# A change to a kernel

A Trainium2 kernel in raw Bass. Each change is traced through the code before it is run; then its result is given, and at the end why.

## The inputs

From the reference program:

~~~python
kernel_name = 'mk_adaln_d2_jaxref_r8_0219d5'
~~~

The reference program's inputs, by name, type and shape:

~~~text
L0_attn_x: float32 [8, 512, 128]
L0_attn_norm1_g: float32 [128]
L0_attn_norm1_b: float32 [128]
L0_attn_qkv_w: float32 [384, 128]
L0_attn_proj_w: float32 [128, 128]
L0_attn_proj_b: float32 [128]
L0_attn_norm2_g: float32 [128]
L0_attn_norm2_b: float32 [128]
L0_attn_fc1_w: float32 [512, 128]
L0_attn_fc1_b: float32 [512]
L0_attn_fc2_w: float32 [128, 512]
L0_attn_fc2_b: float32 [128]
L0_ffn_Wg: float32 [8, 128, 512]
L0_ffn_Wu: float32 [8, 128, 512]
L0_ffn_Wd: float32 [8, 512, 128]
L0_c: float32 [8, 128]
L0_wmod: float32 [128, 768]
L1_attn_Wqkv: float32 [128, 384]
L1_attn_Wout: float32 [128, 128]
L1_attn_head_scales: float32 [8]
L1_attn_head_dirs: float32 [8, 3]
L1_ffn_Wq: float32 [16, 64, 128]
L1_ffn_Wk: float32 [16, 64, 128]
L1_ffn_Wv: float32 [8, 64, 128]
L1_ffn_Ws: float32 [16, 8, 128]
L1_ffn_Wd: float32 [16, 8, 128]
L1_ffn_Wo: float32 [8, 128, 64]
L1_c: float32 [8, 128]
L1_wmod: float32 [128, 768]
~~~

## The kernel

This version passes the check below. Parts that the changes do not touch are left out, as marked.

~~~python
from contextlib import ExitStack
import concourse.bass as bass
from concourse import mybir
F32 = mybir.dt.float32
F32R = mybir.dt.float32r
BF16 = mybir.dt.bfloat16
ALU = mybir.AluOpType
ACT = mybir.ActivationFunctionType
X_AXIS = mybir.AxisListType.X
P = 128
NB = 8
T = 512
NT = T // P
H0, D0 = 16, 8
NJ = 4
NE = 8
H1, D1 = 8, 16
HS, DS = 16, 64
NP = HS // 2
VW = DS + 1
# ... lines 21 to 30 stand in the diff
BIG = 3.0e38
MASKED = -1.0e30
SA0, CA0, GA0, SB0, CB0, GB0, SA1, CA1, GA1, SB1, CB1, GB1 = range(12)
LNS = 6
N1, N2 = NT * H1, NT * HS
A1 = 7
E1 = A1 + N1 + 3
MARKS = {"load": 1, "attn0": 24, "moe_in": 3, "experts": NE * NJ, "attn1": E1 + 6, "gates": 13,
# ... lines 39 to 45 stand in the diff
    return n - by_vector(n, by_v)
def by_vector(n, by_v):
    return sum(m < n for m in by_v)
def head_steps():
    steps = [("queries", 0), ("queries", 1)]
    for m in range(N2):
# ... lines 52 to 83 stand in the diff
def weight(name, m):
    return HEAD1_SHARE if name == "attn1" and A1 < m <= E1 else FINISH_SHARE if name == "finish" else 1
def mark_of(k):
    return k + 1 if k < BEGIN else k + 1 - BEGIN if k < FINISH_AT else (k - FINISH_AT) // 2 + 1 if k < CLOSE_AT else k + 1 - CLOSE_AT
def step_of(k):
    return (*HEAD_STEPS[k], TURN[k]) if 0 <= k < len(HEAD_STEPS) else ("rest", 0, 0)
def build(nc, a, row_table, out):
    ctx = ExitStack()
    with ctx:
        def sb(name, shape, dt=F32):
            return ctx.enter_context(nc.sbuf_tensor(name, shape, dt))
        def sem(name, per=0):
            s = ctx.enter_context(nc.semaphore(name))
            return s, per
# ... lines 98 to 102 left out
        head_of16 = sb("head_of16", [P, H1])
# ... lines 104 to 114 left out
        Wd = sb("Wd", [P, 2, NJ, P])
        W1 = sb("W1", [P, 3 * P])
        Wout = sb("Wout", [P, P])
        WqT = sb("WqT", [P, HS * DS])
# ... lines 119 to 125 stand in the diff
        rows1b = sb("rows1b", [P, P])
        HQ = HS // NQ
        xin = sb("xin", [P, NT, P])
# ... lines 129 to 183 left out
        eq = part(1024, [2 * NT * HS, NE])
        cand = part(2048, [2 * NT * HS, NE])
        oh1 = part(3072, [2 * NT * HS, NE])
        oh2 = part(4096, [2 * NT * HS, NE])
        top = sb("top", [P, 2, 2 * NT * HS])
        pick = sb("pick", [P, 2 * NT * HS])
        sigd = sb("sigd", [P, 2, NT * HS])
# ... lines 191 to 197 stand in the diff
        keys = sb("keys", [P, HS, T], F32R)
        q_high = sb("q_high", [P, 3, HS // 2, P], F32R)
        q_low = sb("q_low", [P, 3, HS // 2, P], F32R)
# ... lines 201 to 214 stand in the diff
            return t[:, :].rearrange("p (i c) -> p i c", i=NT)
        def wait(eng, s, b, k):
            number, offset = b
            k += offset * s[1]
            if not (isinstance(number, int) and number * s[1] + k <= 0):
                eng.wait_ge(s[0], number * s[1] + k)
        small_in = sem("small_in")
        raw_in = sem("raw_in")
        const_g = sem("const_g")
        const_v = sem("const_v")
        setup_pe = sem("setup_pe")
        setup_v = sem("setup_v")
# ... lines 227 to 229 left out
        rows1b_in = sem("rows1b_in", 16)
        table_out = sem("table_out")
        experts_in = [sem("experts_even", 48 * NE // 2), sem("experts_odd", 48 * NE // 2)]
# ... lines 233 to 258 left out
        fc1_ps = sem("fc1_ps", NJ)
        hid_r = sem("hid_r", NJ)
# ... lines 261 to 266 left out
        gu_g = sem("gu_g", NE * NJ)
        gu_u = sem("gu_u", NE * NJ)
        silu_r = sem("silu_r", NE * NJ)
        act_r = sem("act_r", NE * NJ)
        down_ps = sem("down_ps", NE * NJ)
# ... lines 272 to 300 left out
        masko_r = sem("masko_r", 1)
        pv_ps = sem("pv_ps", NT)
        pv_r = sem("pv_r", NT)
        vprod_r = sem("vprod_r", by_pool(NQ * NT, VALUES_V))
        vprod_v = sem("vprod_v", len(VALUES_V))
        vals_r = sem("vals_r", NQ * NT)
        k_ps = sem("k_ps", NP)
        kh_r = sem("kh_r", HS)
        ks_r = sem("ks_r", NP)
# ... lines 310 to 330 stand in the diff
        raw_qkv = part(0, [3, P])
        raw_proj = part(384, [P])
# ... lines 333 to 337 left out
        raw_wo = part(4096, [4, P])
# ... lines 339 to 360 left out
        turns = ([(raw_qkv[:, i, :], qkvT[:, i * P:(i + 1) * P]) for i in range(3)]
                 + [(raw_proj, projT[:, :])]
                 + [(raw_fc1[:, i, :], fc1T[:, i * P:(i + 1) * P]) for i in range(4)]
                 + [(raw_fc2[:, i, :], fc2T[:, i, :]) for i in range(4)]
# ... lines 365 to 371 stand in the diff
        def schedule(stages, work):
            running = {}
            def marks_of(parts):
                return [(name, b, m) for name, b, *some in parts for m in (some[0] if some else range(1, MARKS[name] + 1))]
# ... lines 376 to 394 left out
        def program(eng, stages):
            def of(names, b, offset=0):
                return [(name, (b, offset)) for name in names]
            def after_heads(b, offset=0):
                return [("finish", (b, offset)), ("values", (b, offset + 1), range(1, CLOSE_BEHIND + 1)), ("close", (b, offset)),
                        ("values", (b, offset + 1), range(CLOSE_BEHIND + 1, BEGIN_BEHIND + 1)), ("begin", (b, offset + 1)),
                        ("values", (b, offset + 1), range(BEGIN_BEHIND + 1, MARKS["values"] + 1))]
            schedule(stages, [(of(FRONT_A, 0), []), (of(("experts",), 0), []),
                              (of(FRONT_B, 0), []), (of(FRONT_A, 1) + of(("experts",), 1), of(("values", "begin"), 0))])
            second = eng.alloc_register("second")
            with eng.Fori(1, NB - 1) as b:
                schedule(stages, [(of(("heads",), b, -1), of(FRONT_B, b) + of(FRONT_A, b, 1))])
                eng.reg_mov(second, b)
                c = eng.snap(second, min_val=1, max_val=NB - 2)
                schedule(stages, [(of(("experts",), c, 1), after_heads(c, -1))])
            last = NB - 1
            schedule(stages, [(of(("heads",), last - 1), of(FRONT_B, last)),
                              (after_heads(last, -1), []), (of(("heads", "finish", "close"), last), [])])
        def queries_of(bank_k, odd):
            return bank_k[DS * odd:DS * odd + DS, :].rearrange("p (a t) -> p a t", a=4)
        def own_half(part, j, odd):
            return part[DS * odd:DS * odd + DS, j % 3, :, :].rearrange("p (a o) t -> p a o t", o=2)[:, :, odd, :]
        def other_half(part, j, odd):
            return part[DS - DS * odd:2 * DS - DS * odd, j % 3, :, :].rearrange("p (a o) t -> p a o t", o=2)[:, :, odd, :]
        def value_piece(n):
            i, q = n // NQ, n % NQ
# ... lines 421 to 431 stand in the diff
                             (3, a["L0_attn_norm2_b"]), (8, a["L0_attn_fc2_b"])):
                sp.dma_start(col_rows[row:row + 1, :], src.rearrange("(o p) -> o p", o=1)).then_inc(small_in[0], 16)
            sp.dma_start(col_rows[4:8, :], a["L0_attn_fc1_b"].rearrange("(j p) -> j p", p=P)).then_inc(small_in[0], 16)
            for i in range(NT):
                sp.dma_start(proj_b_row[:, i, :], a["L0_attn_proj_b"].rearrange("(o p) -> o p", o=1)).then_inc(small_in[0], 16)
            sp.dma_start(crow[0], a["L0_c"]).then_inc(small_in[0], 16)
            sp.dma_start(crow[1], a["L1_c"]).then_inc(small_in[0], 16)
            sp.dma_start(scales, a["L1_attn_head_scales"].rearrange("(o h) -> o h", o=1)).then_inc(small_in[0], 16)
            sp.wait_ge(const_g[0], 3)
            sp.dma_start(dirs.rearrange("o (h d) -> o h d", h=H1)[:, :, 0:3],
                         a["L1_attn_head_dirs"].rearrange("(o h) d -> o h d", o=1)).then_inc(small_in[0], 16)
            sp.dma_start(wmod[0], a["L0_wmod"]).then_inc(small_in[0], 16)
            sp.dma_start(wmod[1], a["L1_wmod"]).then_inc(small_in[0], 16)
            sp.wait_ge(setup_done[0], 1)
            sp.dma_start(row_table, rtab.rearrange("b m c -> b (m c)")).then_inc(table_out[0], 16)
            def expert(b, e):
                wait(sp, down_ps, b, NJ * (e - 1) if e >= 2 else 0)
                sp.dma_start(Wg[:, e % 2, :], a["L0_ffn_Wg"][e, :, :]).then_inc(experts_in[e % 2][0], 16)
                sp.dma_start(Wu[:, e % 2, :], a["L0_ffn_Wu"][e, :, :]).then_inc(experts_in[e % 2][0], 16)
                sp.dma_start(Wd[:, e % 2, :, :], a["L0_ffn_Wd"][e, :, :].rearrange("(j p) c -> p j c", p=P)).then_inc(experts_in[e % 2][0], 16)
            def experts(b):
# ... lines 453 to 456 left out
            def load(b):
                wait(sp, x3_r, b, 0)
                sp.dma_start(xin[:, :, :], a["L0_attn_x"][bass.ds(b[0] + b[1], 1), :, :].rearrange("o (i p) c -> p (o i) c", p=P)).then_inc(x_in[0], 16)
                if isinstance(b[0], int) and sum(b) == 0:
                    sp.wait_ge(table_out[0], 16)
                sp.dma_start(rows0[:, :, :].rearrange("p m c -> p (m c)"), row_table[bass.ds(b[0] + b[1], 1), 0:3 * P].to_broadcast([P, 3 * P])).then_inc(x_in[0], 16)
                wait(sp, WoutG_r, b, 0)
                sp.dma_start(rows1a[:, :], row_table[bass.ds(b[0] + b[1], 1), 3 * P:4 * P].to_broadcast([P, P])).then_inc(rows1a_in[0], 16)
                expert(b, 0)
# ... lines 466 to 481 stand in the diff
            g.memset(ident[:, :], 0.0)
            g.memset(dirs, 0.0)
# ... lines 484 to 486 left out
            g.memset(head_of16[:, :], 1.0)
# ... lines 488 to 493 left out
            g.memset(nmax[:, :], 0.0).then_inc(const_g[0], 3)
# ... lines 495 to 516 left out
            def attn0(b):
# ... lines 518 to 523 left out
                g.tensor_tensor(x2g, x2[:, :, :], rows0[:, 2:3, :].to_broadcast([P, NT, P]), ALU.mult).then_inc(x2g_r[0], 1)
                wait(g, x2g_r, b, 1)
                wait(g, x_in, b, 32)
                g.tensor_tensor(xg[:, :, :], x2g, xin[:, :, :], ALU.add).then_inc(xg_r[0], 1)
# ... lines 528 to 531 left out
            def attn1(b):
# ... lines 533 to 536 left out
                for h in range(H1 // 2, H1):
                    g.tensor_tensor(k1z[:, h, :], k1T, head_of16[:, h:h + 1].to_broadcast([P, T]), ALU.mult).then_inc(k1z_r[1][0], 1)
                wait(g, rows1a_in, b, 16)
                wait(g, out1_ps, b, 0)
                g.tensor_tensor(WoutG[:, :], Wout[:, :], rows1a[:, :], ALU.mult).then_inc(WoutG_r[0], 1)
# ... lines 542 to 544 left out
            def gates(b):
                yield 2
                for r in range(2):
                    wait(g, topk_v, b, 2 + 5 * r)
                    g.tensor_tensor(cand, eq, first_wins[:, :].unsqueeze(1).to_broadcast([P, 2 * NT * HS, NE]), ALU.mult).then_inc(topk_g[0], 1)
# ... lines 550 to 558 left out
                g.tensor_tensor(w1, o1h, sig[:, 0, :].unsqueeze(2).to_broadcast([P, half, NE]), ALU.mult).then_inc(mix_g[0], 1)
                g.tensor_tensor(w2, o2h, sig[:, 1, :].unsqueeze(2).to_broadcast([P, half, NE]), ALU.mult).then_inc(mix_g[0], 1)
                wait(g, mix_g, b, 2)
                g.tensor_tensor(mixf, w1, w2, ALU.add).then_inc(mix_g[0], 1)
# ... lines 563 to 569 stand in the diff
                        if n >= NPROD:
                            wait(g, vals_r, b, n - NPROD + 1)
# ... lines 572 to 601 stand in the diff
                for i in range(src_tiles):
                    last = pe.transpose(dst[:, i * P:(i + 1) * P], src(i), ident[:, :])
                return last
# ... lines 605 to 630 left out
            def ln_turn(b, n, dst):
                wait(pe, ln_n, b, n + 1)
                transposes(dst, lambda i: nrm[:, i, :]).then_inc(ln_T[0], 1)
# ... lines 634 to 690 left out
            def experts(b):
# ... lines 692 to 782 left out
            def values(b):
                wait(pe, pT_r, b, 0)
                wait(pe, oa_r, b, 0)
                for n in range(NQ * NT):
                    if n == 0:
                        for i in range(2):
                            pe.matmul((TB, OB)[i][:, :], hdT[:, i * P:(i + 1) * P], WvT[:, :], start=True, stop=True).then_inc(pv_ps[0], 1)
                    if n % NQ == 0 and n // NQ in (1, 2):
# ... lines 791 to 796 stand in the diff
                        if p < 2:
                            wait(pe, hdB_r, b, 1)
# ... lines 799 to 801 left out
                        pe.matmul((TB, OB)[p % 2][:, :], WkT[:, p * P:(p + 1) * P], hdB[:, :], start=True, stop=True).then_inc(k_ps[0], 1)
# ... lines 803 to 806 left out
            def heads(b):
                wait(pe, ks_r, b, NP)
                yield from steps(b, BEGIN, FINISH_AT)
            def finish(b):
                yield from steps(b, FINISH_AT, CLOSE_AT)
            def close(b):
                yield from steps(b, CLOSE_AT, len(HEAD_STEPS) + 1)
            def steps(b, first, end):
                for k in range(first, end):
# ... lines 816 to 824 stand in the diff
                        last.then_inc(s_ps[0], 1)
                    if kind == "head":
# ... lines 827 to 829 left out
                        if h2 == 0:
                            wait(pe, q_both, b, j + 1)
# ... lines 832 to 847 stand in the diff
                    kind, m, turn = step_of(k - 3)
                    if kind == "head":
                        i, h = m // HS, m % HS
                        if m == 0:
                            wait(pe, vals_r, b, NQ * NT)
                        if h % GROUP == 0 and m >= GROUP:
                            wait(pe, oa_r, b, m // GROUP)
# ... lines 855 to 865 left out
        def _(s):
# ... lines 867 to 873 left out
            s.dma_start(raw_wo.rearrange("p i (a d) -> p (i a) d", a=2), a["L1_ffn_Wo"].rearrange("e f d -> f e d")).then_inc(raw_in[0], 16)
# ... lines 875 to 882 left out
            def ln_out(b, n, dst, src, scale, bias):
                wait(s, ln_T, b, n)
                s.activation(dst, src, ACT.Identity, scale=scale, bias=bias).then_inc(ln_evac[0], 1)
            def attn0(b):
# ... lines 887 to 891 left out
                for k in range(2):
                    wait(s, emin_r, b, 2 + k)
                    s.activation(kexp[:, 2 * k:2 * k + 2, :], kmin[:, 2 * k:2 * k + 2, :], ACT.Exp).then_inc(eexp_r[0], 1)
                    s.activation(v0[:, 2 * k:2 * k + 2, 0:P], (F2, F3)[k][:, :].rearrange("p (i c) -> p i c", i=2)[:, :, P:2 * P], ACT.Copy).then_inc(v0_r[0], 1)
                yield 11
                wait(s, att0_T, b, 1)
                s.activation(attT[:, :], F1[:, :], ACT.Copy).then_inc(attT0_r[0], 1)
# ... lines 899 to 911 left out
            def experts(b):
# ... lines 913 to 919 left out
            def attn1(b):
# ... lines 921 to 924 left out
                s.activation(q1T[:, :], F0[:, :], ACT.Copy).then_inc(q1_r[0], 1)
                wait(s, qkv1_ps, b, 3)
                s.activation(v1[:, :, :, 0:D1], F3[:, :].rearrange("p (i h d) -> p i h d", i=NT, h=H1), ACT.Copy).then_inc(v1_r[0], 1)
                wait(s, k1_r, b, 1)
                for h in range(H1 // 2):
                    s.activation(k1z[:, h, :], k1T, ACT.Copy, scale=head_of16[:, h:h + 1]).then_inc(k1z_r[0][0], 1)
                yield A1
                for n in range(N1 + 2):
                    if n >= 2:
# ... lines 934 to 936 left out
                        s.activation(p1T[:, m % 2, 0:w], F3[:, 0:w], ACT.Copy).then_inc(p1T_r[0], 1)
# ... lines 938 to 946 left out
                s.activation(attT[:, :], F0[:, :], ACT.Copy).then_inc(attT1_r[0], 1)
# ... lines 948 to 962 left out
            def values(b):
                wait(s, vals_r, b, 0)
                for n in range(NQ * NT):
                    if n == 0 or n % NQ == NQ // 2:
                        for i in (0, 1) if n == 0 else (n // NQ + 1,) if 1 <= n // NQ < NT - 1 else ():
                            wait(s, pv_ps, b, i + 1)
                            if i >= 2:
                                wait(s, vals_r, b, NQ * (i - 1))
                            s.activation(pv[:, i % 2, :], (TB, OB, S0, S1)[i][:, :], ACT.Copy).then_inc(pv_r[0], 1)
                    if n % 4 == 3:
                        p = n // 4
                        wait(s, k_ps, b, p + 1)
                        for odd in range(2):
                            r = DS * odd
                            s.activation(keys[r:r + DS, 2 * p + odd, :], (TB, OB)[p % 2][r:r + DS, :], ACT.Copy).then_inc(kh_r[0], 1)
# ... lines 978 to 986 stand in the diff
                    yield n + 1
            def begin(b):
                yield from steps(b, 0, BEGIN)
            def heads(b):
                yield from steps(b, BEGIN, FINISH_AT)
            def finish(b):
                yield from steps(b, FINISH_AT, CLOSE_AT)
            def close(b):
                yield from steps(b, CLOSE_AT, len(HEAD_STEPS) + 1)
            def steps(b, first, end):
                for k in range(first, end):
                    kind, m, _ = step_of(k - 4)
# ... lines 999 to 1007 stand in the diff
                        s.activation(prT[:, m % 2, :], TB[:, :], ACT.Copy).then_inc(pT_r[0], 1)
                    kind, x, _ = step_of(k - 2)
                    if kind == "queries":
                        wait(s, ql_r, b, x + 1)
                        for part in (q_high, q_low):
                            for odd in range(2):
                                last = s.activation(other_half(part, x, odd), own_half(part, x, odd), ACT.Copy)
                        last.then_inc(q_both[0], 1)
                    kind, x, turn = step_of(k)
                    bank_k = (S0, S1)[turn % 2]
                    if kind == "queries":
                        wait(s, s_ps, b, turn)
                        for odd in range(2):
                            last = s.activation(own_half(q_high, x, odd), queries_of(bank_k, odd), ACT.Copy)
                        last.then_inc(s_out[0], 1)
                    if kind == "head":
                        wait(s, nmax_r, b, x + 1)
                        if x >= 2:
                            wait(s, p_T, b, x - 1)
# ... lines 1027 to 1037 stand in the diff
                     "values": values, "begin": begin,
                        "heads": heads, "finish": finish, "close": close})
        @block.vector
        def _(v):
# ... lines 1042 to 1045 left out
            v.tensor_tensor(sdirs.rearrange("o (h d) -> o h d", h=H1), dirs.rearrange("o (h d) -> o h d", h=H1),
                            scales.unsqueeze(2).to_broadcast([1, H1, D1]), ALU.mult).then_inc(const_v[0], 3)
# ... lines 1048 to 1052 left out
            for l in range(2):
                last = v.tensor_tensor(csil[l], crow[l], crec[l], ALU.mult)
            last.then_inc(const_v[0], 2)
            for n in range((NTURN + 3) // 4):
                part = turns[4 * n:4 * n + 4]
                v.wait_ge(setup_pe[0], n + 1)
                for i, (_, dst) in enumerate(part):
# ... lines 1060 to 1065 stand in the diff
            n = (NTURN + 3) // 4
            v.wait_ge(setup_pe[0], n + 1)
            v.tensor_copy(stage[:, 6, 0:2 * NB], bank[2][:, 0:2 * NB])
            v.tensor_copy(cols[:, :], bank[2][:, 2 * NB:2 * NB + 9])
            v.wait_ge(const_g[0], 12)
            v.tensor_tensor(bias_m, bank[3][:, 0:P], block16, ALU.mult).then_inc(setup_v[0], 1)
            v.wait_ge(setup_v[0], n + 1)
            v.scalar_tensor_tensor(out=bias_m, in0=ident[:, :], scalar=D1 ** -0.5, in1=bias_m, op0=ALU.mult, op1=ALU.add).then_inc(setup_v[0], 1)
# ... lines 1074 to 1077 left out
            def floor_gate(g, s, w, k):
                v.tensor_scalar(s, g, 0.0, 2.0, ALU.is_ge, ALU.mult).then_inc(setup_v[0], 1)
                v.wait_ge(setup_v[0], k + 1)
                v.tensor_scalar(s, s, -1.0, None, ALU.add).then_inc(setup_v[0], 1)
                v.wait_ge(setup_v[0], k + 2)
                v.tensor_tensor(w, g, s, ALU.mult).then_inc(setup_v[0], 1)
# ... lines 1084 to 1086 left out
                v.tensor_tensor(g, w, s, ALU.mult).then_inc(setup_v[0], 1)
# ... lines 1088 to 1103 left out
            def stats_of(b, n, src):
# ... lines 1105 to 1113 left out
                v.tensor_scalar(vareps[:, :], mv[:, :, 1], EPS_LN, None, ALU.add).then_inc(ln_eps[0], 1)
# ... lines 1115 to 1191 left out
            def experts(b):
# ... lines 1193 to 1199 left out
            def attn1(b):
# ... lines 1201 to 1214 left out
                for n in range(N1 + 3):
# ... lines 1216 to 1219 left out
                    if n < N1:
# ... lines 1221 to 1224 left out
                        v.tensor_reduce(nmax1[:, n % 2:n % 2 + 1], (F0, F2)[n % 2][:, 0:w], X_AXIS, ALU.max, negate=True).then_inc(nmax1_r[0], 1)
# ... lines 1226 to 1229 left out
                v.reciprocal(rden1[:, :, :], o1[:, :, :, D1]).then_inc(rden1_r[0], 1)
                wait(v, rden1_r, b, 1)
                v.tensor_tensor(att[:, :, :].rearrange("p i (h d) -> p i h d", h=H1), o1[:, :, :, 0:D1],
                                rden1[:, :, :].unsqueeze(3).to_broadcast([P, NT, H1, D1]), ALU.mult).then_inc(att1_r[0], 1)
# ... lines 1234 to 1236 left out
                v.tensor_tensor(x5[:, :, :], tiles(F2), x4[:, :, :], ALU.add).then_inc(x5_r[0], 1)
# ... lines 1238 to 1242 left out
            def gates(b):
# ... lines 1244 to 1249 left out
                v.tensor_reduce(top[:, 0, :], g, X_AXIS, ALU.max).then_inc(topk_v[0], 1)
                for r in range(2):
# ... lines 1252 to 1259 left out
                    v.tensor_reduce(pick[:, :], cand, X_AXIS, ALU.max).then_inc(topk_v[0], 1)
# ... lines 1261 to 1264 left out
                    if r == 0:
                        wait(v, topk_v, b, 4)
                        v.scalar_tensor_tensor(out=g, in0=oh1, scalar=-BIG, in1=g, op0=ALU.mult, op1=ALU.add).then_inc(topk_v[0], 1)
                        yield 6
                        wait(v, topk_v, b, 5)
                        v.tensor_reduce(top[:, 1, :], g, X_AXIS, ALU.max).then_inc(topk_v[0], 1)
                        yield 7
                wait(v, sig_e, b, 1)
                v.tensor_scalar(sigd[:, :, :], sigd[:, :, :], 1.0, None, ALU.add).then_inc(sig_v[0], 1)
                wait(v, sig_v, b, 1)
# ... lines 1275 to 1286 stand in the diff
                        if n >= NPROD:
                            wait(v, vals_r, b, n - NPROD + 1)
                        v.tensor_tensor(*value_piece(n), ALU.mult).then_inc(vprod_v[0], 1)
                    if n >= 1:
                        m = n - 1
                        i, q = m // NQ, m % NQ
                        if m not in values_v(b):
                            wait(v, vprod_r, b, by_pool(m + 1, values_v(b)))
                        else:
                            wait(v, vprod_v, b, by_vector(m + 1, values_v(b)))
                        v.tensor_reduce(vals[:, i, HQ * q:HQ * q + HQ, 0:DS], prod[:, m % NPROD, :].rearrange("p (h d e) -> p h d e", h=HQ, e=NE), X_AXIS, ALU.add).then_inc(vals_r[0], 1)
                    if n % 4 == 3:
                        p = n // 4
                        for odd in range(2):
                            r = DS * odd
                            wait(v, kh_r, b, 2 * p + odd + 1)
                            last = v.tensor_tensor(keys[DS - r:2 * DS - r, 2 * p + odd, :], (TB, OB)[p % 2][r:r + DS, :], keys[r:r + DS, 2 * p + odd, :], ALU.subtract)
                        last.then_inc(ks_r[0], 1)
                    yield n + 1
# ... lines 1306 to 1312 stand in the diff
                yield from steps(b, FINISH_AT, CLOSE_AT)
# ... lines 1314 to 1358 stand in the diff
                     "values": values, "begin": begin,
                        "heads": heads, "finish": finish, "close": close})
NAMES = ['L0_attn_x', 'L0_attn_norm1_g', 'L0_attn_norm1_b', 'L0_attn_qkv_w', 'L0_attn_proj_w', 'L0_attn_proj_b',
# ... lines 1362 to 1365 left out
def kernel(**inputs):
    import numpy as _np
# ... lines 1368 to 1374 stand in the diff
        arrays[f"in_{name}"] = x
        aps[name] = nc.dram_tensor(f"in_{name}", x.shape, _mybir.dt.from_np(x.dtype), kind="ExternalInput").ap()
    out = nc.dram_tensor("out_0", (NB, T, P), F32, kind="ExternalOutput").ap()
    row_table = nc.dram_tensor("row_table", (NB, 5 * P), F32, kind="Internal").ap()
# ... lines 1379 to 1381 left out
~~~

## The check

Each version is built for the chip and then run in the instruction-level simulator with its race detector on. The run must end, and the outputs must be finite and agree with the reference within bounds. A version can fail by a data race, a semaphore race, a deadlock, NaN or inf, wrong values, a read of memory that it has not written, or a refusal by the build. The simulator fills memory that was never written with NaN and refuses most reads of bytes that still belong to an earlier tile. The race detector takes semaphore waits and drains, with what follows from them, as order. Queue order serves between TensorE's matmuls and transposes, except in the row-tile case below; on another engine it does not order a compute instruction's write after an earlier compute instruction's read, whatever the distance. It also counts as data races, when nothing orders them, two engines on one PSUM bank and 32-partition quadrant, reads included; two matmuls from different row tiles of one tiling mode into one bank and quadrant; and two Pool instructions in which different Q7 cores both read or both write the same 16 partitions, the cores being counted from each operand's start partition. A wait on an engine's compute instruction covers its earlier compute instructions. Most reads of SBUF or PSUM bytes last written under another tensor's name are refused, padding included.

## Change 1, to the kernel above

~~~diff
--- before.py
+++ after.py
@@ -21,10 +21,13 @@
 NQ = 8
 GROUP = 4
 NG = HS // GROUP
+TG = 8
+OGN = P // TG
+HALF = OGN // 2
 QUERIES_AT = (8, 11)
-PIECES_AT = 5
-PIECES_BY = 2
-MIXED_AT = 20
+MIXED_AT = (9, 10)
+RESULT_AT = 12
+BUILD_BEFORE = 4
 HEAD1_SHARE, FINISH_SHARE = 0.35, 1.6
 NPROD = 3
 EPS_LN, EPS_ATTN = 1e-5, 1e-6
@@ -39,7 +42,6 @@
          "values": NQ * NT + 1}
 VALUES_V = [n for n in range(NQ * NT) if n % 4 == 3]
 LAST_VALUES_V = [n for n in range(NQ * NT) if n % 2]
-OUTPUTS_V = [n for n in range(NQ * NT) if n // NQ == NT - 1 and n % 2]
 def values_v(b):
     return LAST_VALUES_V if isinstance(b[0], int) and sum(b) == NB - 1 else VALUES_V
 def by_pool(n, by_v):
@@ -52,32 +54,24 @@
         i, h = m // HS, m % HS
         if i < NT - 1 and h in QUERIES_AT:
             steps.append(("queries", 2 * (i + 1) + QUERIES_AT.index(h)))
-        if m >= HS + MIXED_AT and (m - MIXED_AT) % HS == 0:
-            steps.append(("mixed", (m - MIXED_AT) // HS - 1))
-        if m >= HS + MIXED_AT + 2 and (m - MIXED_AT - 2) % HS == 0:
-            steps.append(("result", (m - MIXED_AT - 2) // HS - 1))
+        if i >= 1 and h in MIXED_AT:
+            steps.append(("mixed", 2 * (i - 1) + MIXED_AT.index(h)))
+        if i >= 1 and h == RESULT_AT:
+            steps.append(("result", i - 1))
         steps.append(("head", m))
-    last = len(steps) - 1
-    steps += [("rest", 0)] * 4 + [("mixed", NT - 2), ("rest", 0), ("result", NT - 2)] + [("rest", 0)] * 6
-    steps += [("mixed", NT - 1), ("rest", 0), ("result", NT - 1)]
-    at = {step: k for k, step in enumerate(steps)}
-    pieces = {}
-    for n in range(NQ * NT):
-        i, q = n // NQ, n % NQ
-        m = (i + 1) * HS + PIECES_AT + PIECES_BY * q
-        if i == NT - 1:
-            k = last + 6 + q
-        else:
-            k = at["head", m] if m < N2 else last + m - N2 + 1
-        pieces[k] = n
-    return steps, pieces, last + 1
-HEAD_STEPS, PIECE_AT, FINISH_AT = head_steps()
-PIECE_STEP = {n: k for k, n in PIECE_AT.items()}
+    end = len(steps)
+    steps += [("rest", 0)] * 6 + [("mixed", 2 * (NT - 1)), ("mixed", 2 * NT - 1), ("rest", 0), ("result", NT - 1)]
+    return steps, end
+HEAD_STEPS, FINISH_AT = head_steps()
+STEP_AT = {step: k for k, step in enumerate(HEAD_STEPS) if step[0] != "rest"}
 TURN = [sum(kind != "rest" for kind, _ in HEAD_STEPS[:k + 1]) for k in range(len(HEAD_STEPS))]
 NTURNS = TURN[-1]
+COPIED = [sum(kind not in ("rest", "result") for kind, _ in HEAD_STEPS[:k + 1]) for k in range(len(HEAD_STEPS))]
+NCOPIED = COPIED[-1]
+BUILD_AT = {STEP_AT["mixed", 2 * i] - BUILD_BEFORE: i for i in range(NT)}
 MARKS["begin"] = BEGIN = 2
 MARKS["heads"] = FINISH_AT - BEGIN
-CLOSE_AT = HEAD_STEPS.index(("mixed", NT - 1))
+CLOSE_AT = STEP_AT["mixed", 2 * (NT - 1)]
 MARKS["finish"] = (CLOSE_AT - FINISH_AT + 1) // 2
 MARKS["close"] = len(HEAD_STEPS) + 1 - CLOSE_AT
 CLOSE_BEHIND, BEGIN_BEHIND = 4, 28
@@ -119,7 +113,8 @@
         WkT = sb("WkT", [P, HS * DS])
         WvT = sb("WvT", [P, NE * DS])
         gatesT = sb("gatesT", [P, 2 * P])
-        WoT = sb("WoT", [P, NJ, P])
+        WoT = sb("WoT", [DS, NE, P])
+        WoG = sb("WoG", [DS, NE, P])
         mod = sb("mod", [P, NB, 12])
         rows0 = sb("rows0", [P, 3, P])
         rows1a = sb("rows1a", [P, P])
@@ -191,7 +186,7 @@
         sig = sb("sig", [P, 2, NT * HS])
         mixv = sb("mixv", [P, NT, HS, NE])
         masko = sb("masko", [P, NT, HS, NE])
-        maskB = sb("maskB", [P, NT, HS, NE])
+        maskR = sb("maskR", [P, NT * OGN, NE])
         pv = sb("pv", [P, 2, NE * DS])
         prod = sb("prod", [P, NPROD, HS * NE * DS // NQ])
         vals = sb("vals", [P, NT, HS, VW])
@@ -201,14 +196,15 @@
         nmax = sb("nmax", [P, 2])
         pr = sb("pr", [P, 2, T])
         prT = sb("prT", [P, 2, T])
-        oa = sb("oa", [P, 2, HS, VW])
-        rden = sb("rden", [P, 2, HS])
-        coef = sb("coef", [P, 2, HS, NE])
-        ym = sb("ym", [P, NE * DS])
-        ymT = sb("ymT", [P, NJ, P])
-        resc = sb("resc", [P, P])
-        resg = sb("resg", [P, P])
+        oa = sb("oa", [P, HS, VW])
+        rden = sb("rden", [P, HS])
+        on = sb("on", [P, HS, DS])
+        onR = sb("onR", [P, OGN, DS])
+        spread = sb("spread", [P, OGN, NE * TG])
+        ymT = sb("ymT", [DS, NE, P])
         xout = sb("xout", [P, NT, P])
+        mask_rows = nc.dram_tensor("mask_rows", (NT * P, HS * NE), F32, kind="Internal").ap()
+        out_rows = nc.dram_tensor("out_rows", (NT, P, HS * DS), F32, kind="Internal").ap()
         bank = [ctx.enter_context(nc.psum_tensor(f"bank{i}", [P, T], F32)) for i in range(8)]
         F0, F1, F2, F3, S0, S1, TB, OB = bank
         def tiles(t):
@@ -310,21 +306,22 @@
         ql_r = sem("ql_r", 2 * NT)
         q_both = sem("q_both", 2 * NT)
         s_ps = sem("s_ps", NTURNS)
-        s_out = sem("s_out", NTURNS)
+        s_out = sem("s_out", NCOPIED)
         nmax_r = sem("nmax_r", N2)
         p_T = sem("p_T", N2)
         pT_r = sem("pT_r", N2)
         hdB_r = sem("hdB_r", 1)
-        maskB_r = sem("maskB_r", 1)
+        mask_out = sem("mask_out", 16)
+        mask_in = sem("mask_in", 16)
+        spread_r = sem("spread_r", NT)
         xcopy_r = sem("xcopy_r", 1)
         o_ps = sem("o_ps", NT * NG)
         oa_r = sem("oa_r", NT * NG)
         rden_r = sem("rden_r", NT)
-        coef_r = sem("coef_r", NT)
-        oprod_r = sem("oprod_r", by_pool(NQ * NT, OUTPUTS_V))
-        oprod_v = sem("oprod_v", len(OUTPUTS_V))
-        ym_r = sem("ym_r", NQ * NT)
-        resg_r = sem("resg_r", NT)
+        on_r = sem("on_r", NT)
+        on_out = sem("on_out", 16 * NT)
+        onR_in = sem("onR_in", 16 * NT)
+        WoG_r = sem("WoG_r", 1)
         xout_r = sem("xout_r", NT)
         stored = sem("stored", 16)
         block = ctx.enter_context(nc.Block())
@@ -365,7 +362,7 @@
                  + [(raw_wq[:, i, :], WqT[:, i * P:(i + 1) * P]) for i in range(8)]
                  + [(raw_wk[:, i, :], WkT[:, i * P:(i + 1) * P]) for i in range(8)]
                  + [(raw_wv[:, i, :], WvT[:, i * P:(i + 1) * P]) for i in range(4)]
-                 + [(raw_wo[:, i, :], WoT[:, i, :]) for i in range(4)]
+                 + [(raw_wo[:, i, :], WoT[:, 2 * i:2 * i + 2, :]) for i in range(4)]
                  + [(raw_gates[:, i, :], gatesT[:, i * P:(i + 1) * P]) for i in range(2)]
                  + [(wq1, wq1T)])
         NTURN = len(turns)
@@ -421,11 +418,6 @@
             return (prod[:, n % NPROD, :].rearrange("p (h d e) -> p h d e", h=HQ, e=NE),
                     pv[:, i % 2, :].rearrange("p (e d) -> p d e", e=NE).unsqueeze(1).to_broadcast([P, HQ, DS, NE]),
                     mixv[:, i, HQ * q:HQ * q + HQ, :].unsqueeze(2).to_broadcast([P, HQ, DS, NE]))
-        def output_piece(n):
-            i, q = n // NQ, n % NQ
-            return (prod[:, n % NPROD, :].rearrange("p (d h) -> p d h", h=HS),
-                    oa[:, i % 2, :, 0:DS].rearrange("p h d -> p d h"),
-                    coef[:, i % 2, :, q].unsqueeze(1).to_broadcast([P, DS, HS]))
         @block.sync
         def _(sp):
             for row, src in ((0, a["L0_attn_norm1_g"]), (1, a["L0_attn_norm1_b"]), (2, a["L0_attn_norm2_g"]),
@@ -466,16 +458,35 @@
                 expert(b, 1)
                 yield 1
             def values(b):
+                wait(sp, masko_r, b, 1)
+                sp.dma_start(mask_rows.rearrange("(i p) c -> p i c", p=P), masko[:, :, :, :].rearrange("p i h e -> p i (h e)")).then_inc(mask_out[0], 16)
+                yield CLOSE_BEHIND
+                wait(sp, mask_out, b, 16)
+                sp.dma_start(maskR[:, :, :], mask_rows.rearrange("(n t) (h e) -> (t h) n e", t=TG, e=NE)).then_inc(mask_in[0], 16)
                 yield NQ * NT // 2
-                wait(sp, xout_r, b, 0)
+                wait(sp, WoG_r, b, 0)
                 sp.dma_start(rows1b[:, :], row_table[bass.ds(b[0] + b[1], 1), 4 * P:5 * P].to_broadcast([P, P])).then_inc(rows1b_in[0], 16)
                 yield MARKS["values"]
+            def head_rows(b, i):
+                wait(sp, on_r, b, i + 1)
+                sp.dma_start(out_rows[i, :, :], on[:, :, :].rearrange("p h d -> p (h d)")).then_inc(on_out[0], 16)
+                wait(sp, on_out, b, 16 * (i + 1))
+                sp.dma_start(onR[:, :, :], out_rows[i, :, :].rearrange("(g t) (h d) -> (t h) g d", t=TG, d=DS)).then_inc(onR_in[0], 16)
+            def heads(b):
+                for i in range(NT - 1):
+                    yield mark_of(STEP_AT["head", HS * i + HS - 1] + 4)
+                    head_rows(b, i)
+                yield MARKS["heads"]
+            def finish(b):
+                yield MARKS["finish"] - 1
+                head_rows(b, NT - 1)
+                yield MARKS["finish"]
             def close(b):
                 yield MARKS["close"] - 1
                 wait(sp, xout_r, b, NT)
                 sp.dma_start(out[bass.ds(b[0] + b[1], 1), :, :].rearrange("o (i p) c -> p (o i) c", p=P), xout[:, :, :]).then_inc(stored[0], 16)
                 yield MARKS["close"]
-            program(sp, {"load": load, "experts": experts, "values": values, "close": close})
+            program(sp, {"load": load, "experts": experts, "values": values, "heads": heads, "finish": finish, "close": close})
             sp.wait_ge(stored[0], 16 * NB)
         @block.gpsimd
         def _(g):
@@ -563,7 +574,6 @@
                 yield MARKS["gates"]
             def values(b):
                 wait(g, mix_g, b, 3)
-                wait(g, ym_r, b, 0)
                 for n in range(NQ * NT):
                     if n not in values_v(b):
                         wait(g, pv_r, b, n // NQ + 1)
@@ -572,30 +582,12 @@
                         g.tensor_tensor(*value_piece(n), ALU.mult).then_inc(vprod_r[0], 1)
                     yield n + 1
             def heads(b):
-                wait(g, vals_r, b, NQ * NT)
-                wait(g, maskB_r, b, 1)
-                yield from mixing(b, BEGIN, FINISH_AT)
-            def finish(b):
-                yield from mixing(b, FINISH_AT, CLOSE_AT)
-            def mixing(b, first, end):
-                for i in range(NT):
-                    if not first <= PIECE_STEP[NQ * (i + 1) - 1]:
-                        continue
-                    if first <= PIECE_STEP[NQ * i] < end:
-                        yield mark_of(PIECE_STEP[NQ * i] - 3)
-                        wait(g, rden_r, b, i + 1)
-                        g.tensor_tensor(coef[:, i % 2, :, :], maskB[:, i, :, :], rden[:, i % 2, :].unsqueeze(2).to_broadcast([P, HS, NE]), ALU.mult).then_inc(coef_r[0], 1)
-                        wait(g, coef_r, b, i + 1)
-                    for q in range(NQ):
-                        n = NQ * i + q
-                        if first <= PIECE_STEP[n] < end:
-                            if n not in OUTPUTS_V:
-                                if n >= NPROD:
-                                    wait(g, ym_r, b, n - NPROD + 1)
-                                g.tensor_tensor(*output_piece(n), ALU.mult).then_inc(oprod_r[0], 1)
-                            yield mark_of(max(PIECE_STEP[n] - 2, first))
+                wait(g, rows1b_in, b, 16)
+                wait(g, s_ps, b, 0)
+                g.tensor_tensor(WoG[:, :, :], WoT[:, :, :], rows1b[0:DS, :].unsqueeze(1).to_broadcast([DS, NE, P]), ALU.mult).then_inc(WoG_r[0], 1)
+                yield MARKS["heads"]
             program(g, {"attn0": attn0, "moe_in": moe_in, "attn1": attn1, "gates": gates, "values": values,
-                        "heads": heads, "finish": finish})
+                        "heads": heads})
         @block.tensor
         def _(pe):
             def transposes(dst, src, src_tiles=NT):
@@ -791,6 +783,7 @@
                         i = n // NQ + 1
                         if i == 2:
                             wait(pe, s_out, b, 0)
+                            wait(pe, xout_r, b, 0)
                         pe.matmul((S0, S1)[i % 2][:, :], hdT[:, i * P:(i + 1) * P], WvT[:, :], start=True, stop=True).then_inc(pv_ps[0], 1)
                     if n % 4 == 2:
                         p = n // 4
@@ -816,9 +809,14 @@
                     kind, x, turn = step_of(k)
                     bank_k = (S0, S1)[turn % 2]
                     if kind != "rest" and turn > 2:
-                        wait(pe, s_out, b, turn - 2)
-                        if HEAD_STEPS[TURN.index(turn - 2)][0] == "queries":
-                            wait(pe, ql_r, b, HEAD_STEPS[TURN.index(turn - 2)][1] + 1)
+                        before = TURN.index(turn - 2)
+                        what, y = HEAD_STEPS[before]
+                        if what == "result":
+                            wait(pe, xout_r, b, y + 1)
+                        else:
+                            wait(pe, s_out, b, COPIED[before])
+                        if what == "queries":
+                            wait(pe, ql_r, b, y + 1)
                     if kind == "queries":
                         for p in range(4):
                             last = pe.matmul(bank_k[:, p * P:(p + 1) * P], WqT[:, (4 * (x % 2) + p) * P:(4 * (x % 2) + p + 1) * P], hdB[:, (x // 2) * P:(x // 2 + 1) * P], start=True, stop=True)
@@ -832,16 +830,21 @@
                         pe.matmul(bank_k[:, :], q_high[:, j % 3, h2, :], keys[:, h, :], start=True, stop=False)
                         pe.matmul(bank_k[:, :], q_low[:, j % 3, h2, :], keys[:, h, :], start=False, stop=True).then_inc(s_ps[0], 1)
                     if kind == "mixed":
-                        wait(pe, ym_r, b, NQ * (x + 1))
-                        transposes(bank_k, lambda j: ym[:, j * P:(j + 1) * P]).then_inc(s_ps[0], 1)
+                        wait(pe, onR_in, b, 16 * (x // 2 + 1))
+                        wait(pe, spread_r, b, x // 2 + 1)
+                        for g in range(HALF):
+                            n = HALF * (x % 2) + g
+                            last = pe.matmul(bank_k[0:DS, g * NE * TG:(g + 1) * NE * TG], onR[:, n, :], spread[:, n, :], start=True, stop=True)
+                        last.then_inc(s_ps[0], 1)
                     if kind == "result":
-                        wait(pe, s_out, b, TURN[HEAD_STEPS.index(("mixed", x))])
-                        for j in range(NJ):
-                            last = pe.matmul(bank_k[:, 0:P], ymT[:, j, :], WoT[:, j, :], start=(j == 0), stop=(j == NJ - 1))
+                        wait(pe, s_out, b, COPIED[STEP_AT["mixed", 2 * x + 1]])
+                        wait(pe, WoG_r, b, 1)
+                        for e in range(NE):
+                            last = pe.matmul(bank_k[:, 0:P], ymT[:, e, :], WoG[:, e, :], start=(e == 0), stop=(e == NE - 1))
                         last.then_inc(s_ps[0], 1)
                     kind, m, turn = step_of(k - 2)
                     if kind == "head":
-                        wait(pe, s_out, b, turn)
+                        wait(pe, s_out, b, COPIED[k - 2])
                         if m >= 1:
                             wait(pe, pT_r, b, m)
                         transposes(TB, lambda j: pr[:, m % 2, j * P:(j + 1) * P]).then_inc(p_T[0], 1)
@@ -978,9 +981,6 @@
                     if n == 0:
                         wait(s, ql_r, b, 0)
                         s.activation(hdB[:, :], hdT[:, :], ACT.Copy).then_inc(hdB_r[0], 1)
-                        wait(s, coef_r, b, 0)
-                        wait(s, masko_r, b, 1)
-                        s.activation(maskB[:, :, :, :].rearrange("p i h e -> p (i h e)"), masko[:, :, :, :].rearrange("p i h e -> p (i h e)"), ACT.Copy).then_inc(maskB_r[0], 1)
                     if n == NQ * NT // 2:
                         wait(s, stored, b, 0)
                         s.activation(xout[:, :, :], x5[:, :, :], ACT.Copy).then_inc(xcopy_r[0], 1)
@@ -999,9 +999,9 @@
                     if kind == "head" and m % GROUP == GROUP - 1:
                         c, i = m // GROUP, m // HS
                         wait(s, o_ps, b, c + 1)
-                        if c % NG == 0 and i >= 2:
-                            wait(s, ym_r, b, NQ * (i - 1))
-                        s.activation(oa[:, i % 2, GROUP * (c % NG):GROUP * (c % NG + 1), :].rearrange("p h d -> p (h d)"), OB[:, 0:GROUP * VW], ACT.Copy).then_inc(oa_r[0], 1)
+                        if c % NG == 0:
+                            wait(s, on_r, b, i)
+                        s.activation(oa[:, GROUP * (c % NG):GROUP * (c % NG + 1), :].rearrange("p h d -> p (h d)"), OB[:, 0:GROUP * VW], ACT.Copy).then_inc(oa_r[0], 1)
                     kind, m, _ = step_of(k - 2)
                     if kind == "head":
                         wait(s, p_T, b, m + 1)
@@ -1027,11 +1027,11 @@
                         s.activation(pr[:, x % 2, :], bank_k[:, :], ACT.Exp, bias=nmax[:, x % 2:x % 2 + 1]).then_inc(s_out[0], 1)
                     if kind == "mixed":
                         wait(s, s_ps, b, turn)
-                        s.activation(ymT[:, :, :].rearrange("p j t -> p (j t)"), bank_k[:, :], ACT.Copy).then_inc(s_out[0], 1)
-                    if kind == "result":
-                        wait(s, s_ps, b, turn)
-                        wait(s, xout_r, b, x)
-                        s.activation(resc[:, :], bank_k[:, 0:P], ACT.Copy).then_inc(s_out[0], 1)
+                        if x % 2 == 0:
+                            wait(s, xout_r, b, x // 2)
+                        to = ymT[:, :, P // 2 * (x % 2):P // 2 * (x % 2 + 1)].rearrange("d e (g t) -> d g e t", t=TG)
+                        of = bank_k[0:DS, :].rearrange("d (g e t) -> d g e t", g=HALF, e=NE)
+                        s.activation(to, of, ACT.Copy).then_inc(s_out[0], 1)
                     if k + 1 == end or mark_of(k + 1) > mark_of(k):
                         yield mark_of(k)
             program(s, {"attn0": attn0, "moe_in": moe_in, "experts": experts, "attn1": attn1, "gates": gates,
@@ -1060,6 +1060,9 @@
                     src = bank[n % 2][:, i * P:(i + 1) * P]
                     if 12 <= 4 * n + i < 20:
                         last = v.tensor_scalar(dst, src, DS ** -0.5, None, ALU.mult)
+                    elif 32 <= 4 * n + i < 36:
+                        for odd in range(2):
+                            last = v.tensor_copy(dst[:, odd, :], src[DS * odd:DS * odd + DS, :])
                     else:
                         last = v.tensor_copy(dst, src)
                 last.then_inc(setup_v[0], 1)
@@ -1275,12 +1278,12 @@
                 v.reciprocal(sig[:, :, :], sigd[:, :, :]).then_inc(sig_v[0], 1)
                 yield 12
                 wait(v, topk_v, b, 9)
-                wait(v, maskB_r, b, 0)
+                wait(v, mask_in, b, 0)
                 v.tensor_tensor(masko[:, :, :, :].rearrange("p i h e -> p (i h) e"), oh1[:, half:n, :], oh2[:, half:n, :], ALU.add).then_inc(masko_r[0], 1)
                 yield MARKS["gates"]
             def values(b):
                 wait(v, mix_g, b, 3)
-                wait(v, ym_r, b, 0)
+                wait(v, oa_r, b, 0)
                 for n in range(NQ * NT + 1):
                     if n in values_v(b):
                         wait(v, pv_r, b, n // NQ + 1)
@@ -1306,7 +1309,6 @@
             def begin(b):
                 yield from steps(b, 0, BEGIN)
             def heads(b):
-                wait(v, rows1b_in, b, 16)
                 wait(v, xcopy_r, b, 1)
                 yield from steps(b, BEGIN, FINISH_AT)
             def finish(b):
@@ -1314,45 +1316,38 @@
             def close(b):
                 yield from steps(b, CLOSE_AT, len(HEAD_STEPS) + 1)
             def steps(b, first, end):
-                def piece(n):
-                    if n not in OUTPUTS_V:
-                        wait(v, oprod_r, b, by_pool(n + 1, OUTPUTS_V))
-                    else:
-                        if n >= NPROD:
-                            wait(v, ym_r, b, n - NPROD + 1)
-                        v.tensor_tensor(*output_piece(n), ALU.mult).then_inc(oprod_v[0], 1)
-                        wait(v, oprod_v, b, by_vector(n + 1, OUTPUTS_V))
-                    if n % NQ == 0:
-                        wait(v, s_ps, b, TURN[HEAD_STEPS.index(("mixed", n // NQ - 1))] if n else 0)
-                    v.tensor_reduce(ym[:, (n % NQ) * DS:(n % NQ + 1) * DS], prod[:, n % NPROD, :].rearrange("p (d h) -> p d h", h=HS), X_AXIS, ALU.add).then_inc(ym_r[0], 1)
-                def out_tile(i):
-                    wait(v, s_out, b, TURN[HEAD_STEPS.index(("result", i))])
-                    v.tensor_tensor(resg[:, :], resc[:, :], rows1b[:, :], ALU.mult).then_inc(resg_r[0], 1)
-                    wait(v, resg_r, b, i + 1)
-                    v.tensor_tensor(xout[:, i, :], resg[:, :], xout[:, i, :], ALU.add).then_inc(xout_r[0], 1)
                 for k in range(first, end):
+                    kind, m, _ = step_of(k - 1)
+                    if kind == "result":
+                        wait(v, s_ps, b, TURN[k - 1])
+                        v.tensor_tensor(xout[:, m, :], (S0, S1)[TURN[k - 1] % 2][:, 0:P], xout[:, m, :], ALU.add).then_inc(xout_r[0], 1)
+                    kind, m, turn = step_of(k)
+                    if kind == "head":
+                        wait(v, s_ps, b, turn)
+                        if m >= 2:
+                            wait(v, s_out, b, COPIED[STEP_AT["head", m - 2]])
+                        v.tensor_reduce(nmax[:, m % 2:m % 2 + 1], (S0, S1)[turn % 2][:, :], X_AXIS, ALU.max, negate=True).then_inc(nmax_r[0], 1)
+                    kind, m, turn = step_of(k - 1)
+                    if kind == "queries":
+                        wait(v, s_out, b, COPIED[k - 1])
+                        for odd in range(2):
+                            last = v.tensor_tensor(own_half(q_low, m, odd), queries_of((S0, S1)[turn % 2], odd), own_half(q_high, m, odd), ALU.subtract)
+                        last.then_inc(ql_r[0], 1)
                     kind, m, _ = step_of(k - 4)
                     if kind == "head" and m % HS == HS - 1:
                         i = m // HS
                         wait(v, oa_r, b, NG * (i + 1))
-                        v.reciprocal(rden[:, i % 2, :], oa[:, i % 2, :, DS]).then_inc(rden_r[0], 1)
-                    kind, m, _ = step_of(k - 1)
-                    if kind == "result":
-                        out_tile(m)
-                    kind, m, turn = step_of(k)
-                    if kind == "head":
-                        wait(v, s_ps, b, turn)
-                        if m >= 2:
-                            wait(v, s_out, b, TURN[HEAD_STEPS.index(("head", m - 2))])
-                        v.tensor_reduce(nmax[:, m % 2:m % 2 + 1], (S0, S1)[turn % 2][:, :], X_AXIS, ALU.max, negate=True).then_inc(nmax_r[0], 1)
-                    kind, m, turn = step_of(k - 1)
-                    if kind == "queries":
-                        wait(v, s_out, b, turn)
-                        for odd in range(2):
-                            last = v.tensor_tensor(own_half(q_low, m, odd), queries_of((S0, S1)[turn % 2], odd), own_half(q_high, m, odd), ALU.subtract)
-                        last.then_inc(ql_r[0], 1)
-                    if k in PIECE_AT:
-                        piece(PIECE_AT[k])
+                        v.reciprocal(rden[:, :], oa[:, :, DS]).then_inc(rden_r[0], 1)
+                        wait(v, rden_r, b, i + 1)
+                        wait(v, s_ps, b, TURN[STEP_AT["mixed", 2 * i - 1]] if i else 0)
+                        v.tensor_tensor(on[:, :, :], oa[:, :, 0:DS], rden[:, :].unsqueeze(2).to_broadcast([P, HS, DS]), ALU.mult).then_inc(on_r[0], 1)
+                    if k in BUILD_AT:
+                        i = BUILD_AT[k]
+                        wait(v, mask_in, b, 16)
+                        wait(v, s_ps, b, TURN[STEP_AT["mixed", 2 * i - 1]] if i else 0)
+                        v.tensor_tensor(spread[:, :, :].rearrange("p g (e t) -> p (g e) t", t=TG),
+                                        maskR[:, OGN * i:OGN * i + OGN, :].rearrange("p g e -> p (g e)").unsqueeze(2).to_broadcast([P, OGN * NE, TG]),
+                                        head_of16[:, :].unsqueeze(1).to_broadcast([P, OGN * NE, TG]), ALU.mult).then_inc(spread_r[0], 1)
                     if k + 1 == end or mark_of(k + 1) > mark_of(k):
                         yield mark_of(k)
             program(v, {"attn0": attn0, "moe_in": moe_in, "experts": experts, "attn1": attn1, "gates": gates,
@@ -1368,7 +1363,7 @@
     import concourse.bacc as _bacc
     from concourse import mybir as _mybir
     from concourse.bass_utils import run_bass_kernel_spmd as _run
-    nc = _bacc.Bacc("TRN2", target_bir_lowering=False, num_devices=1)
+    nc = _bacc.Bacc("TRN2", target_bir_lowering=False, num_devices=1, dynamic_dma_scratch_size=1024)
     arrays, aps = {}, {}
     for name in NAMES:
         x = _np.ascontiguousarray(inputs[name])
~~~

### Trace

1. The diff in order.
   - Constants: `TG=8`, `OGN=16`, `HALF=8`. Two "mixed" turns per tile at h=9,10 and "result" at h=12. `COPIED` counts turns other than results, and `BUILD_AT` is new.
   - Buffers: `WoT` becomes [64,8,128]; `WoG`, `maskR`, `on`, `onR`, `spread` and DRAM `mask_rows`, `out_rows` are added; `oa` and `rden` become single; `maskB`, `coef`, `ym`, `resc`, `resg` go.
   - Semaphores: six go and seven come.
   - Setup: Wo transposes are split into halves.
   - SP: mask and `on` go through DRAM; `rows1b` waits on `WoG_r`.
   - Pool: head mixing goes, and one `WoG` product comes.
   - PE: new mixed and result matmuls, new waits.
   - ACT: `oa` and `ymT` copies change. Vector: normalise, spread, and add the result from PSUM.
   - Build: DMA scratch drops to 1024.

2. Space. `WoT`+`WoG` add 6144 B, `oa` −4160, `rden` −64, `coef` −1024, `ym` −2048, `ymT` +2048, `resc`/`resg` −1024, `on`+`onR`+`spread` +12288. `maskR` equals `maskB`. Net is +12160 B. The scratch goes from the 16 KiB the Trainium skill (SBUF) gives to 1024 B, freeing 15360. Printed DMAs come from SP and ACT, which use no Pool ring. The growth is covered.

3. Setup of `WoT`. Turn indices are 3+1+4+4=12, wq 12–19, wk 20–27, wv 28–31, wo 32–35, matching `32 <= 4 * n + i < 36`. The transpose of `raw_wo[:, i, :]` has (a d) on partitions; `src[DS*odd:...]` goes to `dst[:, odd, :]`, so e=2i+odd. Correct.

4. Do the DRAM layouts describe one partition stride? In `mask_rows`, t steps 128 elements and h steps 8 with count 16, so (t h) is stride 8, count 128. In `out_rows`, t steps 1024 and h 64×16=1024, which also merges. `maskR` has n=512/8=64=NT*OGN. The SBUF sides keep partitions in dim 0. Legal.

5. Arithmetic. Partition p=16t+h. `head_of16[p,t']`, used as the 16-row head mask for `k1z`, is 1 where p//16=t'. `spread[p,g,(e t')]` is the mask times that, so matmul g yields [64,64] of d by (e,t), summed over h. Eight of them fill 512 columns, one bank. ACT places them at tokens 64·(x%2)+8g+t. Result sums eight K=64 products with `WoG`, already scaled by rows1b per column; `on` already carries 1/denominator. The value equals the old one. The eight `start=True` writes use disjoint columns and never accumulate; the Trainium skill (PSUM) says only bits are cleared.

6. Turn counting. A middle tile runs head 8, mixed, head 9, mixed, head 10, queries, head 11, result, head 12. `s_out` increments for queries, head and mixed only, as `COPIED` counts. When turn−2 is a result, PE waits `xout_r` y+1; Vector issues that add at step k+1, first in the step. PE needs it at k+2, so nothing circular. Across batches, values uses S0/S1 after `wait(pe, s_out, b, 0)` and `wait(pe, xout_r, b, 0)`.

7. Tail: end=FINISH_AT. `on` for tile 3 is at end+3 (finish mark 2), SP's `head_rows` in mark 3, mixed at end+6=CLOSE_AT, result at end+9, xout at end+10, the last k. SP in heads yields the mark of head+4 and then waits `on_r`, after Vector's step; tile 0's mixed comes at head+11. Every dependency points forward.

8. Reuse of `on`, `onR`, `out_rows`. Vector waits `s_ps` for mixed 2i−1 before writing `on`. That implies `onR_in`, and SP issued that DMA only after `on_out`. So both DMAs and the PE reads of tile i−1 are done, and SP's next writes follow `on_r`. For i=0 the wait is all of the previous batch. DMA increments never overlap on `on_out` or `onR_in`. Closed.

9. Single `oa` and `rden`. ACT waits `on_r` i at c%NG==0, so the old tile was consumed. Vector overwrites `rden` after reading it itself, and queue order does not count. `wait(v, oa_r, b, NG*(i+1))` follows an ACT copy that itself waited `on_r` i, which closes the WAR. `rden_r` covers reciprocal to product.

10. Is `maskR` overwritten while batch b−1's last spread reads it? That spread is at end+2 in finish. SP's `mask_in` DMA waits only `mask_out`, and `masko` for b may be ready during heads(b−1). However SP runs finish(b−1) before values(b), and there waits `on_r` 4, incremented at end+3 by Vector, later than the spread. A wait on an engine's compute instruction covers its earlier compute ones. Closed. `masko` itself is rewritten after `wait(v, mask_in, b, 0)`, which implies `mask_out`; `mask_rows` is rewritten only after that `masko_r`.

11. `spread` is rewritten after `s_ps` of mixed 2i−1. `ymT` is rewritten after `xout_r` x//2, following the result matmuls that read it. For x odd the other half is written within the same tile. PE waits `s_out` at COPIED of mixed 2x+1. Closed.

12. `WoG`: Pool waits `rows1b_in` and `s_ps` b,0, so all readers of the last batch finished; operands start at partition 0 in SBUF. PE waits `WoG_r` b,1. SP reloads `rows1b` after `WoG_r` b,0. No cycle.

13. Removed waits. Pool loses `ym_r` before writing `prod` slots 0–2. Its `pv_r` b,1 follows ACT, which waited `vals_r` b,0, so the old reduces are done. The last batch's Vector write at n=1 has the same cover. Pool also loses `vals_r` in heads, which ordered `mixv` readers before the next gates. Pool's gates wait `topk_v`, a Vector increment after Vector's values(b−1), whose reduces followed Pool's own products. `vals` against PE reads: Vector now waits `oa_r` b,0, which implies `o_ps`. Closed.

14. PSUM. The xout add has one PSUM operand. ACT does not touch that bank then, and PE returns only after `xout_r`. The result matmuls use one row tile, rows 0–63, so no row-tile conflict arises. `xout` order holds by `xcopy_r` and `stored`; the final store waits `xout_r` NT.

15. No fault is found. The riskiest new access is the `maskR` reload against the final spread of the previous batch, closed by SP's `wait(sp, on_r, b, i + 1)` in finish. Residual risk lies in left-out scheduler lines and the small scratch. The forecast is a pass.

Verdict before the run: it passes the check (chance of passing: 82 in 100).

### Result

The version passed the check.

## Why change 1 passed

A near version deadlocked:

~~~text
DeadlockException: Deadlock detected!
simulate(): machine quiescent with 6 timeline(s) still parked — deadlock:
  Core 0: ACT waits for PE, PE waits for SP, SP waits for DVE, DVE waits for ACT.
  The program has branches, so an instruction said to be still to come may never run.
  Core 0: ACT is stuck at I-8338 (RegisterAlu, just before kernel.py:1043): s_ps (Sem193) is 81 and must be >= 82. PE I-1856 (Matmult, kernel.py:840) adds 1 on each pass of its loop, and PE is stuck in that loop at I-3910; 249 more instructions would add to it.
[cut]
~~~

From that version to this one (the hunks that bear on the fault; 5 others are left out):

~~~diff
--- before.py
+++ after.py
@@ -489,6 +479,7 @@
                 yield MARKS["heads"]
             def finish(b):
+                yield MARKS["finish"] - 1
+                head_rows(b, NT - 1)
                 yield MARKS["finish"]
-                head_rows(b, NT - 1)
             def close(b):
                 yield MARKS["close"] - 1
~~~

The fragile place is the transfer of tile 3, which every PE `mixed` turn of the tail needs: `wait(pe, onR_in, b, 16 * (x // 2 + 1))`. Vector makes `on` at `FINISH_AT`+3 (finish mark 2 of 3), and mixed 6 starts at `CLOSE_AT` = `FINISH_AT`+6. The passing SP stage yields `MARKS["finish"] - 1`, then runs `head_rows(b, NT - 1)`, then yields the last mark, so both DMAs are queued before `close`.

The near version calls `head_rows` after its last yield. Marks alone then no longer place those DMAs before SP's later stages.

The code gives 64 heads + 8 queries + 8 mixed + 4 results = 84 turns. Turns 82, 83 and 84 are the tail of the first batch. `s_ps (Sem193) is 81 and must be >= 82` is therefore ACT waiting for mixed 6. "PE waits for SP" fits `onR_in` missing its last 16.

Whether the DMAs were late or never emitted is hidden in the left-out body of `schedule`. Which SP wait faces DVE is likewise not named. Either way the same rule is broken: an in-order queue must receive a transfer before waits that depend on its consumer.

Reuse of `on` and `onR` holds through Vector's `s_ps` wait for mixed 2i−1, reached only after `onR_in`.

On a chip. No chip run of this version is shown, and a pass in the simulator leaves that open.

The trace in hindsight. The forecast was right. Step 7 decided it: `on` at end+3, SP's `head_rows` in finish mark 3, mixed 6 at end+6, with all dependencies pointing forward. That is the ordering the near version lost. Steps 8 and 10 close the reuse of `on`, `onR` and `maskR`. Step 2's coverage relied on no DMA in the left-out lines needing the larger Pool scratch, step 5's reading of `head_of16` on its use for `k1z`, since its full construction is not printed, and step 7 on the left-out body of `schedule`. The pass settles these doubts for the build and the simulator: the space fits with the 1024 scratch, the head mask gives right values, and the stages are emitted in a workable order.

To carry over. When a DMA hand-off is added to a stage generator on an in-order queue, check that it is issued before the generator's last yield and before any later stage's wait that depends on its consumer.
